# A change to a kernel

A Trainium2 kernel in raw Bass. Each change is traced through the code before it is run; then its result is given, and at the end why.

## The inputs

From the reference program:

~~~python
kernel_name = 'mk_perceiver_d4_seqx_r4_d57b8e'
~~~

The reference program's inputs, by name, type and shape:

~~~text
x: float32 [1, 128, 256]
ctx_1024: float32 [1, 12544, 256]
fside_SxS2_0: float32 [128, 12544]
fside_BxS2_0: float32 [1, 12544]
mask_BxS2_ik0: int32 [1, 12544]
mask_Bx1x1xS2_fk0: float32 [1, 1, 1, 12544]
L0_xattn_q_w: float32 [256, 256]
L0_xattn_q_b: float32 [256]
L0_xattn_k_w: float32 [256, 256]
L0_xattn_k_b: float32 [256]
L0_xattn_v_w: float32 [256, 256]
L0_xattn_v_b: float32 [256]
L0_attn_Wq: float32 [256, 256]
L0_attn_bq: float32 [256]
L0_attn_Wk: float32 [256, 256]
L0_attn_bk: float32 [256]
L0_attn_Wv: float32 [256, 256]
L0_attn_bv: float32 [256]
L0_ffn_Wg: float32 [256, 16]
L0_ffn_bg: float32 [16]
L0_ffn_w1: float32 [16, 256, 256]
L0_ffn_b1: float32 [16, 1]
L0_ffn_w2: float32 [16, 256, 256]
L0_ffn_b2: float32 [16, 1]
L0_ffn_w3: float32 [16, 256, 256]
L0_ffn_b3: float32 [16, 1]
L1_xattn_Wk: float32 [256, 256]
L1_xattn_bk: float32 [256]
L1_xattn_Wv: float32 [256, 256]
L1_xattn_bv: float32 [256]
L1_xattn_Wq: float32 [256, 256]
L1_xattn_bq: float32 [256]
L1_xattn_Wo: float32 [256, 256]
L1_xattn_bo: float32 [256]
L1_attn_Wq: float32 [256, 256]
L1_attn_Wk: float32 [256, 256]
L1_attn_Wv: float32 [256, 256]
L1_attn_Wb: float32 [256, 4]
L1_attn_conv_q_w: float32 [256, 4]
L1_attn_conv_k_w: float32 [256, 4]
L1_attn_conv_v_w: float32 [256, 4]
L1_attn_ms_w3: float32 [256, 3]
L1_attn_ms_w15: float32 [256, 15]
L1_attn_ms_w31: float32 [256, 31]
L1_attn_kernel_mix_w: float32 [192, 64]
L1_attn_channel_mixer_w: float32 [256, 256]
L1_attn_fusion_w1: float32 [268, 512]
L1_attn_fusion_b1: float32 [512]
L1_attn_fusion_w2: float32 [512, 12]
L1_attn_fusion_b2: float32 [12]
L1_attn_o_norm_w: float32 [64]
L1_attn_Wo: float32 [256, 256]
L1_ffn_gate_w: float32 [256, 8]
L1_ffn_w1: float32 [8, 256, 512]
L1_ffn_b1: float32 [8, 512]
L1_ffn_ln1_g: float32 [8, 512]
L1_ffn_ln1_b: float32 [8, 512]
L1_ffn_w2: float32 [8, 512, 256]
L1_ffn_b2: float32 [8, 256]
L1_ffn_ln_g: float32 [256]
L1_ffn_ln_b: float32 [256]
L2_xattn_wq: float32 [256, 256]
L2_xattn_bq: float32 [256]
L2_xattn_wk: float32 [256, 256]
L2_xattn_bk: float32 [256]
L2_xattn_wv: float32 [256, 256]
L2_xattn_bv: float32 [256]
L2_xattn_wo: float32 [256, 256]
L2_xattn_bo: float32 [256]
L2_attn_W: float32 [256, 768]
L2_ffn_w1: float32 [256, 1024]
L2_ffn_b1: float32 [1024]
L2_ffn_w2: float32 [1024, 256]
L2_ffn_b2: float32 [256]
L3_xattn_Wq: float32 [256, 256]
L3_xattn_bq: float32 [256]
L3_xattn_Wk: float32 [256, 256]
L3_xattn_bk: float32 [256]
L3_xattn_Wv: float32 [256, 256]
L3_xattn_bv: float32 [256]
L3_xattn_Wo: float32 [256, 256]
L3_xattn_bo: float32 [256]
L3_attn_ln_w: float32 [256]
L3_attn_ln_b: float32 [256]
L3_attn_w_qkv: float32 [768, 256]
L3_attn_w_out: float32 [256, 256]
L3_ffn_centroids: float32 [8, 256]
L3_ffn_ln_g: float32 [8, 256]
L3_ffn_ln_b: float32 [8, 256]
L3_ffn_w1: float32 [8, 1024, 256]
L3_ffn_b1: float32 [8, 1024]
L3_ffn_w2: float32 [8, 256, 1024]
L3_ffn_b2: float32 [8, 256]
~~~

## The kernel

This version passes the check below. Parts that the changes do not touch are left out, as marked.

~~~python
from contextlib import ExitStack
import numpy as np
import concourse.bass as bass
from concourse import mybir
F32 = mybir.dt.float32
I32 = mybir.dt.int32
F32R = mybir.dt.float32r
ALU = mybir.AluOpType
ACT = mybir.ActivationFunctionType
AX = mybir.AxisListType.X
P = 128
D = 256
DC = D // P
NKEYS = 12544
# ... lines 15 to 18 left out
class Module:
    def __init__(self, nc, name):
        self.nc, self.name, self.stack, self.sems = nc, name, ExitStack(), {}
    def sb(self, name, shape, dtype=F32):
        return self.stack.enter_context(self.nc.sbuf_tensor(f"{self.name}_{name}", shape, dtype))
    def ps(self, name, shape=(P, 512), dtype=F32):
        return self.stack.enter_context(self.nc.psum_tensor(f"{self.name}_{name}", list(shape), dtype))
    def sem(self, name):
        if name not in self.sems:
            self.sems[name] = self.nc.alloc_semaphore(f"{self.name}_{name}")
        return self.sems[name]
# ... lines 30 to 50 left out
def cross_attention(nc, st, name, w, mask_kind):
    m = Module(nc, name)
    sb, ps, sem = m.sb, m.ps, m.sem
# ... lines 54 to 59 left out
    xnT = sb("xnT", [P, DC, P])
# ... lines 61 to 94 left out
    p_proj, p_oT = ps("p_proj"), ps("p_oT")
    HIGH, LOW = 0, 1
    PRODUCTS = ((HIGH, HIGH), (HIGH, LOW), (LOW, HIGH))
# ... lines 98 to 129 left out
    with nc.Block() as block:
        @block.sync
        def _(e):
            ctx_dram = w["ctxT"].rearrange("(c p) n -> p c n", p=P)
            def load(b, odd):
# ... lines 135 to 142 left out
                if mask_kind:
                    if late:
                        e.wait_ge(sem("mask_made"), b - 1)
                    src = w["mask"]
# ... lines 147 to 219 left out
        def _(e):
# ... lines 221 to 224 left out
            def project(b, odd, part, half=None):
# ... lines 226 to 233 left out
                steps = [(a, c, c == 0 and a == PRODUCTS[0], c == DC - 1 and a == PRODUCTS[-1])
# ... lines 235 to 346 left out
                i.then_inc(sem("out_made"), 1)
        @block.scalar
        def _(e):
            e.wait_ge(sem("stats"), 2)
            e.activation(rstd[:, 0:1], rstd[:, 1:2], ACT.Sqrt).then_inc(sem("root"), 1)
            def copy_proj(b, odd, part):
                nk = keys(b)
                e.wait_ge(sem("projected"), b * 4 + part + 1)
                if part < 2:
                    e.activation(kT[:, odd, HIGH, part, 0:nk], p_proj[:, 0:nk], ACT.Identity,
                                 bias=bias_k[:, part:part + 1]).then_inc(sem("k_high"), 1)
# ... lines 358 to 367 left out
            def body(b, odd):
                first, last = isinstance(b, int) and b == 0, isinstance(b, int) and b == LAST
                nk = keys(b)
                for h in range(HX):
# ... lines 372 to 374 left out
                    e.activation(prob[:, h % P_RING, 0:nk], p_s[h % S_RING][:, 0:nk], ACT.Exp,
                                 bias=neg_max[:, odd, h:h + 1]).then_inc(sem("exped"), 1)
# ... lines 377 to 408 left out
        def _(e):
# ... lines 410 to 423 left out
            def k_low(b, odd, part):
                nk = keys(b)
                e.wait_ge(sem("k_high"), b * 2 + part + 1)
                e.scalar_tensor_tensor(kT[:, odd, LOW, part, 0:nk], p_proj[:, 0:nk], bias_k[:, part:part + 1],
                                       kT[:, odd, HIGH, part, 0:nk].bitcast(F32), ALU.add,
                                       ALU.subtract).then_inc(sem("proj_copied"), 1)
# ... lines 430 to 518 left out
            if has_wo:
# ... lines 520 to 523 left out
                e.wait_ge(sem("out_made"), 1)
# ... lines 525 to 531 left out
NB = NKEYS // KB2
QUADS = 4
SLOTS = 8
WAVES = 16
LAG = 7
RING = 3
# ... lines 538 to 541 left out
PRODUCTS = ((HIGH, HIGH), (HIGH, LOW), (LOW, HIGH))
def cross_attention_turned(nc, st, name, w, mask_kind):
    m = Module(nc, name)
    sb, ps, sem = m.sb, m.ps, m.sem
# ... lines 546 to 552 left out
    xnT = sb("xnT", [P, DC, P])
# ... lines 554 to 559 left out
    ones = sb("ones", [2, P])
# ... lines 561 to 585 left out
    p_proj, p_oT = ps("p_proj"), ps("p_oT")
# ... lines 587 to 606 left out
    with nc.Block() as block:
        @block.sync
        def _(e):
# ... lines 610 to 617 left out
            def stack(b):
                odd = b % 2
                if b >= 2:
                    e.wait_ge(sem("s_made"), s_done(s_at((b - 2) * WAVES + 15, 1)))
# ... lines 622 to 668 left out
        def _(e):
            e.memset(ones[:], 1.0).then_inc(sem("ones_made"), 1)
            e.wait_ge(sem("ones_made"), 1)
            e.tensor_scalar(minus[:], ones[:], -1.0, None, ALU.mult).then_inc(sem("minus_made"), 1)
# ... lines 673 to 676 left out
            else:
                e.nop().then_inc(sem("nat_set"), 1)
# ... lines 679 to 683 left out
            def make_mask():
                e.wait_ge(sem("mask_loaded"), 16)
                if mask_kind == "int":
                    e.tensor_scalar(mask[:], raw[:], 0.0, -BIG, ALU.is_gt, ALU.mult).then_inc(sem("mask_split"), 1)
# ... lines 688 to 692 left out
                e.tensor_tensor(mask_part[:, LOW], mask[:], mask_part[:, HIGH].bitcast(F32), ALU.subtract).then_inc(sem("mask_split"), 1)
            def split_ctx(b):
# ... lines 695 to 700 left out
                e.tensor_tensor(ctx_part[:, odd, LOW], ctx[:], ctx_part[:, odd, HIGH].bitcast(F32),
                                ALU.subtract).then_inc(sem("ctx_split"), 1)
# ... lines 703 to 705 left out
            def take_step(b):
# ... lines 707 to 709 left out
                e.tensor_tensor(step[:], tops[:, b % 2, :, 2], top[:, b % 2], ALU.subtract).then_inc(sem("stepped"), 1)
# ... lines 711 to 728 left out
        def _(e):
            def project(b, i, bank):
                odd = b % 2
                steps = [(a, c, c == 0 and a == PRODUCTS[0], c == DC - 1 and a == PRODUCTS[-1])
                         for a in PRODUCTS for c in range(DC)]
                if i < 4:
                    part, half = i // 2, i % 2
# ... lines 736 to 752 left out
            def maxima(g, r):
                b, j, half = g // WAVES, g // 4 % 4, g % 4 // 2
# ... lines 755 to 764 left out
            def scores(u):
                b, half = u // WAVES, u % 4 // 2
# ... lines 767 to 784 left out
            def values(k):
                q, half = k // 2, k % 2
# ... lines 787 to 817 left out
            e.matmul(s_bank[1][:, 0:D], ones[0:1, :], bias_q[:], start=False, stop=True).then_inc(sem("q_made"), 1)
# ... lines 819 to 850 left out
            if has_wo:
# ... lines 852 to 859 left out
                mm.then_inc(sem("out_made"), 1)
        @block.scalar
        def _(e):
            def evacuate(b, i, bank):
                e.wait_ge(sem("projected"), b * ITEMS + i + 1)
                if i < 4:
                    part, half = i // 2, i % 2
                    if i == 0 and b >= 2:
                        for j in range(QUADS):
                            e.wait_ge(sem(f"k_stacked_{b % 2}_{j}"), b // 2 * 6 * 16)
                    e.activation(kT[:, b % 2, HIGH, part, half * HALF:(half + 1) * HALF], bank[:, 0:HALF], ACT.Identity,
                                 bias=bias_k[:, part:part + 1]).then_inc(sem("k_high"), 1)
                else:
                    tt = v_tiles(i)
                    if i == 4 and b >= 2:
                        e.wait_ge(sem("valued"), 8 * (b - 1))
                    e.activation(v[:, b % 2, tt[0]:tt[0] + len(tt), :, 0:HD],
                                 bank[:, 0:len(tt) * D].rearrange("p (t h d) -> p t h d", t=len(tt), h=HX),
                                 ACT.Copy).then_inc(sem("v_made"), 1)
            def exps(u, r):
                k, half = u // 2, u % 4 // 2
# ... lines 881 to 909 left out
            for i, bank in enumerate([p_proj] + m_bank):
                evacuate(0, i, bank)
# ... lines 912 to 914 left out
            for i, bank in enumerate([s_bank[2], p_oT, s_bank[0], p_proj]):
                evacuate(0, 4 + i, bank)
            for g in range(LAST_G):
# ... lines 918 to 921 left out
                if u % WAVES == 2 and u > 2:
                    copy_out(u // WAVES - 1)
                if g % 2 == 1 and g // WAVES + 1 < NB:
                    evacuate(g // WAVES + 1, g % WAVES // 2, p_proj)
                if g % 4 == 1 and 0 <= g // 4 - 1 < NB * QUADS:
                    copy_q(g // 4 - 1)
                if g % WAVES == 4 and g > 4 and g // WAVES - 1 < NB:
                    rise(g // WAVES - 1)
        @block.vector
        def _(e):
            def k_low(b, i, bank):
                part, keys = i // 2, slice(i % 2 * HALF, (i % 2 + 1) * HALF)
                e.wait_ge(sem("k_high"), 4 * b + i + 1)
                e.scalar_tensor_tensor(kT[:, b % 2, LOW, part, keys], bank[:, 0:HALF], bias_k[:, part:part + 1],
                                       kT[:, b % 2, HIGH, part, keys].bitcast(F32), ALU.add, ALU.subtract).then_inc(sem("k_split"), 1)
# ... lines 937 to 944 left out
            e.tensor_scalar(xn[:], x[:], mean_var[:, 0:1], rstd[:, 1:2], ALU.subtract, ALU.mult).then_inc(sem("normed"), 1)
            e.wait_ge(sem("xn_turned"), 1)
            e.tensor_copy(xnT[:].rearrange("p c n -> p (c n)"), s_bank[0][:, 0:D]).then_inc(sem("xnT_copied"), 1)
            e.wait_ge(sem("k_weights_high"), 1)
            e.tensor_tensor(wk_part[:, LOW], wk, wk_part[:, HIGH].bitcast(F32), ALU.subtract).then_inc(sem("k_weights_split"), 1)
            e.wait_ge(sem("ctx_0_high"), 1)
            e.tensor_tensor(ctx_part[:, 0, LOW], ctx[:], ctx_part[:, 0, HIGH].bitcast(F32), ALU.subtract).then_inc(sem("ctx_0_split"), 1)
            e.wait_ge(sem("v_weights_high"), 1)
            e.tensor_tensor(wv_part[:, LOW], wv, wv_part[:, HIGH].bitcast(F32), ALU.subtract).then_inc(sem("v_weights_split"), 1)
            e.wait_ge(sem("k_bias"), 16)
            for i, bank in enumerate([p_proj] + m_bank):
                k_low(0, i, bank)
# ... lines 957 to 962 left out
            e.scalar_tensor_tensor(heads[:, :, 2 * HD:3 * HD].bitcast(F32R), made, float(HD) ** -0.5, heads[:, :, 0:HD],
                                   ALU.mult, ALU.subtract).then_inc(sem("nat_filled"), 1)
# ... lines 965 to 967 left out
            def top_of(g, r):
                b, half = g // WAVES, g % 4 // 2
                n, h = m_at(g, r), g // 4 % 4 * 4 + g % 2 * 2 + r
                e.wait_ge(sem("m_made"), m_done(n))
                e.tensor_reduce(tops[:, b % 2, h, half:half + 1], m_bank[n % RING][:, 0:HALF], AX,
# ... lines 973 to 984 left out
            def split_top(q):
# ... lines 986 to 994 left out
                e.tensor_tensor(columns(q, LOW).bitcast(F32R), t, columns(q, HIGH), ALU.subtract).then_inc(sem("raised"), 1)
            def accumulate(b):
                n = m_o_at(b)
                e.wait_ge(sem("m_made"), m_done(n))
                e.wait_ge(sem("scaled"), b + 1)
                a = acc[:, :, 0:HD + 1]
                e.tensor_tensor(a, a, m_bank[n % RING][:].rearrange("p (h d) -> p h d", h=HX)[:, :, 0:HD + 1],
                                ALU.add).then_inc(sem("m_free"), 1)
            for g in range(LAST_G):
# ... lines 1004 to 1009 stand in the diff
                    top_of(g, 1)
                if g % 4 == 0 and 0 < g <= WAVE_END:
# ... lines 1012 to 1019 stand in the diff
            for p in range(2):
                e.tensor_tensor(o[:, p * P:(p + 1) * P].rearrange("q (j r d) -> q j r d", j=4, r=2),
                                acc[:].rearrange("q (j p r) d -> q p j r d", j=4, p=2)[:, p, :, :, 0:HD],
                                rsum[:].rearrange("q (j p r) -> q p j r", j=4, p=2)[:, p].unsqueeze(3).broadcast_to([P, 4, 2, HD]),
                                ALU.mult).then_inc(sem("rsum"), 1)
            e.wait_ge(sem("rsum"), 3)
            e.wait_ge(sem("out_weights"), 48 if has_wo else 16)
            e.tensor_tensor(o[:], o[:], bias_v[:], ALU.add).then_inc(sem("o_final"), 1)
            e.wait_ge(sem("o_final"), 1)
            if has_wo:
# ... lines 1030 to 1033 left out
                e.wait_ge(sem("out_made"), 1)
                e.tensor_tensor(x[:], x[:], p_proj[:, 0:D], ALU.add)
# ... lines 1036 to 1040 left out
    def link(i):
        count[0] += 1
        i.then_inc(sem, 1)
        e.wait_ge(sem, count[0])
# ... lines 1045 to 1047 left out
def norm_vector(e, m, link, tag, scratch, src, out, eps=1e-5):
    stats, mean_var, rstd = scratch
    link(e.bn_stats(stats[:], src))
# ... lines 1051 to 1054 left out
    e.tensor_scalar(out, src, mean_var[:, 0:1], rstd[:, 1:2], ALU.subtract, ALU.mult).then_inc(m.sem(f"{tag}_normed"), 1)
# ... lines 1056 to 1059 left out
def turn_chunks(e, ident, bank, src, chunks=DC):
    for c in range(chunks):
        i = e.transpose(bank[:, c * P:(c + 1) * P], src[:, c * P:(c + 1) * P], ident[:])
# ... lines 1063 to 1073 left out
def chunked(w):
    return w.rearrange("(c p) n -> p c n", p=P)
def one_head_attention(nc, st, name, w, kind):
    m = Module(nc, name)
    sb, ps, sem = m.sb, m.ps, m.sem
    x, ident = st["x"], st["ident"]
    columns = kind == "columns"
    scale = float(D) ** -0.5
    scratch = norm_scratch(m, "ln")
    xn, xnT = sb("xn", [P, D]), sb("xnT", [P, DC, P])
# ... lines 1084 to 1090 left out
    p_x, p_q, p_k, p_v, p_s, p_t, p_o = (ps(n) for n in ("p_x", "p_q", "p_k", "p_v", "p_s", "p_t", "p_o"))
    loads = [(wq, chunked(w["wq"])), (wk, chunked(w["wk"])), (wv, chunked(w["wv"])), (mask, w["mask"])]
    if columns:
        loads += [(bq, w["bq"]), (bk, w["bk"]), (bv, w["bv"])]
    with nc.Block() as block:
        @block.sync
        def _(e):
            for t, src in loads:
                e.dma_start(t[:], src).then_inc(sem("weights"), 16)
        @block.tensor
        def _(e):
# ... lines 1102 to 1104 left out
            e.wait_ge(sem("weights"), 16 * len(loads))
            project_turned(e, p_q, wq, xnT)
            project_turned(e, p_k, wk, xnT).then_inc(sem("qk_made"), 1)
            project_rows(e, p_v[:, 0:D], xnT, wv).then_inc(sem("v_made"), 1)
# ... lines 1109 to 1123 left out
            e.matmul(p_o[:, 0:D], probs_by_key[:], v[:], start=True, stop=True).then_inc(sem("out_made"), 1)
        @block.scalar
        def _(e):
            norm_scalar(e, m, "ln", scratch)
            e.wait_ge(sem("qk_made"), 1)
            e.wait_ge(sem("weights"), 16 * len(loads))
            for c in range(DC):
                part = p_k[:, c * P:(c + 1) * P]
                i = e.activation(kT[:, c, :], part, ACT.Identity, bias=bk[:, c:c + 1]) if columns else \
# ... lines 1133 to 1138 left out
            e.activation(prob[:], s[:], ACT.Exp, bias=low[:, 0:1], accum_out=total[:]).then_inc(sem("exped"), 1)
        @block.vector
        def _(e):
# ... lines 1142 to 1144 left out
            e.tensor_copy(xnT[:].rearrange("p c n -> p (c n)"), p_x[:, 0:D]).then_inc(sem("xnT_copied"), 1)
            e.wait_ge(sem("qk_made"), 1)
            e.wait_ge(sem("weights"), 16 * len(loads))
# ... lines 1148 to 1166 left out
            if columns:
                e.tensor_scalar(prob[:], prob[:], inv[:, 0:1], None, ALU.mult).then_inc(sem("prob_scaled"), 1)
                e.wait_ge(sem("out_made"), 1)
                e.tensor_tensor(x[:], x[:], p_o[:, 0:D], ALU.add)
            else:
                e.wait_ge(sem("prob_turned"), 1)
                e.tensor_copy(probT[:], p_t[:, 0:P]).then_inc(sem("probT_copied"), 1)
                e.wait_ge(sem("out_made"), 1)
                e.scalar_tensor_tensor(x[:], p_o[:, 0:D], inv[:, 0:1], x[:], ALU.mult, ALU.add)
    m.end()
def token_choice_experts(nc, st, name, w):
    m = Module(nc, name)
    sb, ps, sem = m.sb, m.ps, m.sem
    x, ident = st["x"], st["ident"]
    E, K, RING = 16, 64, 8
    scratch = norm_scratch(m, "ln")
    xn, xnT = sb("xn", [P, D]), sb("xnT", [P, DC, P])
    wg, bg = sb("wg", [P, DC, E]), sb("bg", [E, 1])
    b12, b3 = sb("b12", [P, 2, E]), sb("b3", [E, 1])
    w1, w2, w3 = (sb(n, [P, RING, DC, D]) for n in ("w1", "w2", "w3"))
    logits = sb("logits", [E, P])
    top, low, total, inv = (sb(n, [E, 1]) for n in ("top", "low", "total", "inv"))
    prob, left, taken, best = sb("prob", [E, P]), sb("left", [E, P]), sb("taken", [E, P]), sb("best", [E, 8])
# ... lines 1190 to 1193 left out
    with nc.Block() as block:
        @block.sync
        def _(e):
            for t, src in ((wg, chunked(w["wg"])), (bg, w["bg"]), (b12, w["b12"]), (b3, w["b3"])):
                e.dma_start(t[:], src).then_inc(sem("gate_weights"), 16)
            for x_ in range(E):
                if x_ >= RING:
                    e.wait_ge(sem("y_made"), x_ - RING + 1)
                for t, src in ((w1, w["w1"]), (w2, w["w2"]), (w3, w["w3"])):
                    e.dma_start(t[:, x_ % RING, :, :], chunked(src[x_])).then_inc(sem(f"expert_loaded_{x_ % RING}"), 16)
        @block.tensor
        def _(e):
# ... lines 1206 to 1212 left out
            def layers(x_, k):
                r = x_ % 2
                if k == 1:
# ... lines 1216 to 1218 left out
                    project_turned(e, p_h1[r], w1[:, x_ % RING], xnT).then_inc(sem("h1_made"), 1)
                if k == 2:
# ... lines 1221 to 1223 left out
                    project_turned(e, p_h2[r], w2[:, x_ % RING], h1[:, r]).then_inc(sem("h2_made"), 1)
# ... lines 1225 to 1241 left out
        def _(e):
            norm_scalar(e, m, "ln", scratch)
            e.wait_ge(sem("low"), 1)
            e.activation(prob[:], logits[:], ACT.Exp, bias=low[:, 0:1], accum_out=total[:]).then_inc(sem("exped"), 1)
            for x_ in range(E):
# ... lines 1247 to 1250 left out
                e.activation(h1[:, x_ % 2].rearrange("p c n -> p (c n)"), p_h1[x_ % 2][:, 0:D], ACT.Relu,
                             bias=b12[:, 0, x_:x_ + 1]).then_inc(sem("h1_done"), 1)
# ... lines 1253 to 1255 left out
                e.activation(h2[:, x_ % 2].rearrange("p c n -> p (c n)"), p_h2[x_ % 2][:, 0:D], ACT.Relu,
                             bias=b12[:, 1, x_:x_ + 1]).then_inc(sem("h2_done"), 1)
        @block.vector
        def _(e):
# ... lines 1260 to 1262 left out
            e.tensor_copy(xnT[:].rearrange("p c n -> p (c n)"), p_w[:, 0:D]).then_inc(sem("xnT_copied"), 1)
# ... lines 1264 to 1271 left out
            for k in range(K // 8):
                src = prob if k == 0 else left
# ... lines 1274 to 1276 left out
            e.tensor_tensor(taken[:], prob[:], left[:], ALU.mult).then_inc(sem("taken"), 1)
# ... lines 1278 to 1287 left out
def top_two_experts(nc, st, name, w):
    m = Module(nc, name)
    sb, ps, sem = m.sb, m.ps, m.sem
    x, ident = st["x"], st["ident"]
    E, H = 8, 512
    HC = H // P
    scratch, scratch2 = norm_scratch(m, "ln"), norm_scratch(m, "out")
    xn, xnT = sb("xn", [P, D]), sb("xnT", [P, DC, P])
    gate = sb("gate", [P, DC, E])
    w1 = sb("w1", [P, E, DC, H])
    w2 = sb("w2", [P, E, HC, D])
    b1 = sb("b1", [1, E, H])
    g1, b1n = sb("g1", [P, E, HC]), sb("b1n", [P, E, HC])
    b2 = sb("b2", [E, D])
    out_g, out_b = sb("out_g", [P, D]), sb("out_b", [P, D])
    ones = sb("ones", [1, P])
    logits, total, inv, low = sb("logits", [P, E]), sb("total", [P, 1]), sb("inv", [P, 1]), sb("low", [P, 1])
    gates, best, wanted = sb("gates", [P, 2 * E]), sb("best", [P, 8]), sb("wanted", [P, 8])
    left, chosen, weight = sb("left", [P, 2 * E]), sb("chosen", [P, E]), sb("weight", [P, E])
# ... lines 1307 to 1312 left out
    p_h, p_t, p_y = ([ps(f"{n}{i}") for i in range(2)] for n in ("p_h", "p_t", "p_y"))
    with nc.Block() as block:
        @block.sync
        def _(e):
            small = ((gate, chunked(w["gate"])), (b1, w["b1"]), (g1, w["g1"]), (b1n, w["b1n"]), (b2, w["b2"]),
                     (out_g, w["out_g"]), (out_b, w["out_b"]))
            for t, src in small:
                e.dma_start(t[:], src).then_inc(sem("small_weights"), 16)
            for x_ in range(E):
                e.dma_start(w1[:, x_], chunked(w["w1"][x_])).then_inc(sem(f"w1_loaded_{x_}"), 16)
            for x_ in range(E):
                e.dma_start(w2[:, x_], chunked(w["w2"][x_])).then_inc(sem(f"w2_loaded_{x_}"), 16)
        @block.gpsimd
        def _(e):
            e.memset(ones[:], 1.0).then_inc(sem("constants"), 1)
# ... lines 1328 to 1332 left out
        def _(e):
# ... lines 1334 to 1337 left out
            project_rows(e, p_g[:, 0:E], xnT, gate).then_inc(sem("gated"), 1)
            e.wait_ge(sem("constants"), 1 + E + 8)
            for x_ in range(E):
                e.wait_ge(sem(f"w1_loaded_{x_}"), 16)
# ... lines 1342 to 1346 left out
                i.then_inc(sem("h_made"), 1)
# ... lines 1348 to 1350 left out
            e.matmul(p_g[:, 0:D], weightT[:], b2[:], start=True, stop=True).then_inc(sem("b2_made"), 1)
            def second(x_):
# ... lines 1353 to 1356 left out
                project_rows(e, p_y[x_ % 2][:, 0:D], a[:, x_ % 2], w2[:, x_], HC).then_inc(sem("y_made"), 1)
# ... lines 1358 to 1366 left out
        def _(e):
            norm_scalar(e, m, "ln", scratch)
            e.wait_ge(sem("low"), 1)
            e.activation(gates[:, 0:E], logits[:], ACT.Exp, bias=low[:, 0:1], accum_out=total[:]).then_inc(sem("exped"), 1)
            for x_ in range(E):
                e.wait_ge(sem("h_made"), x_ + 1)
                e.copy(h[:, x_], p_h[x_ % 2][:]).then_inc(sem("h_copied"), 1)
# ... lines 1374 to 1376 left out
            for x_ in range(E):
# ... lines 1378 to 1380 left out
                for c in range(HC):
                    i = e.activation(a[:, x_ % 2, c, :], p_t[x_ % 2][:, c * P:(c + 1) * P], ACT.Gelu,
                                     bias=b1n[:, x_, c:c + 1], scale=g1[:, x_, c:c + 1])
# ... lines 1384 to 1386 left out
        def _(e):
# ... lines 1388 to 1390 left out
            e.tensor_copy(xnT[:].rearrange("p c n -> p (c n)"), p_x[:, 0:D]).then_inc(sem("xnT_copied"), 1)
# ... lines 1392 to 1420 left out
            for x_ in range(E):
                e.tensor_scalar(h[:, x_], h[:, x_], mean_var[:, x_, 0:1], rstd[:, 1, x_:x_ + 1],
                                ALU.subtract, ALU.mult).then_inc(sem("h_normed"), 1)
# ... lines 1424 to 1439 left out
def delta_rule_attention(nc, st, name, w):
    m = Module(nc, name)
    sb, ps, sem = m.sb, m.ps, m.sem
    x, ident = st["x"], st["ident"]
    NH, HW = 4, 64
    LEVELS = 7
    H2 = 2 * D
    HC = H2 // P
    G = 3 * NH
    scratch = norm_scratch(m, "ln")
    xn, xnT = sb("xn", [P, D]), sb("xnT", [P, DC, P])
# ... lines 1451 to 1495 left out
    def half(h):
        return slice(HW * (h % 2), HW * (h % 2) + HW), h // 2
    with nc.Block() as block:
        @block.sync
        def _(e):
            for n, (t, src) in enumerate(loads):
                e.dma_start(t, src).then_inc(sem("first_weights" if n < first_loads else "weights"), 16)
# ... lines 1503 to 1507 left out
        def _(e):
# ... lines 1509 to 1512 left out
            for i in range(3):
                project_turned(e, bank[1 + i], wqkv[:, i], xnT).then_inc(sem("qkv_made"), 1)
            project_rows(e, bank[0][:, 0:NH], xnT, wb).then_inc(sem("beta_made"), 1)
# ... lines 1516 to 1521 left out
            for n, (src, b) in enumerate(((nat[:, 1], 1), (kb[:], 2), (nat[:, 0], 3))):
                e.wait_ge(sem("rows_ready"), n + 1)
                turn_chunks(e, ident, bank[b], src.rearrange("p a b -> p (a b)")).then_inc(sem("rows_turned"), 1)
# ... lines 1525 to 1548 left out
            e.wait_ge(sem("weights"), ALL)
            e.wait_ge(sem("ms_made"), 1)
            for unit in range(12):
                h, j, scale, chunk, side = unit // 3, unit % 3, unit // 4, unit // 2 % 2, unit % 2
# ... lines 1553 to 1576 left out
            project_rows(e, bank[2][:, 0:D], oT, wo).then_inc(sem("out_made"), 1)
        @block.scalar
        def _(e):
# ... lines 1580 to 1591 left out
            for n, (dst, b) in enumerate(((kT, 1), (kbT, 2), (qT, 3))):
                e.wait_ge(sem("rows_turned"), n + 1)
                e.copy(flat(dst), bank[b][:, 0:D]).then_inc(sem("turned_copied"), 1)
# ... lines 1595 to 1599 left out
            e.wait_ge(sem("weights"), ALL)
# ... lines 1601 to 1608 left out
        def _(e):
# ... lines 1610 to 1612 left out
            e.tensor_copy(flat(xnT), bank[0][:, 0:D]).then_inc(sem("xnT_copied"), 1)
            e.wait_ge(sem("first_weights"), FIRST)
            for i in range(3):
                e.wait_ge(sem("pre_copied"), i + 1)
                for j in range(4):
                    for c in range(DC):
                        src, tap, dst = pre[:, i, c, j:j + P], short[:, i, c, j:j + 1], conv[:, i, c, :]
                        t = e.tensor_scalar(dst, src, tap, None, ALU.mult) if j == 0 else \
                            e.scalar_tensor_tensor(dst, src, tap, dst, ALU.mult, ALU.add)
# ... lines 1622 to 1628 left out
                e.nop().then_inc(sem("convolved"), 1)
# ... lines 1630 to 1643 left out
            e.nop().then_inc(sem("branch_copied"), 1)
# ... lines 1645 to 1648 left out
            e.nop().then_inc(sem("rows_ready"), 1)
# ... lines 1650 to 1653 left out
            e.nop().then_inc(sem("rows_ready"), 1)
            e.wait_ge(sem("weights"), ALL)
            for n, (dst, out) in enumerate(((AT, 2), (locT, 6))):
                e.wait_ge(sem("products"), n + 1)
                for odd in range(2):
                    d = dst[:, odd:NH:2, :]
# ... lines 1660 to 1669 left out
            def convolve(first, last):
                for k in range(first, min(last, len(every_tap))):
                    s, j = every_tap[k]
                    at = LEAD - (TAPS[s] - 1) + j
                    for c in range(DC):
                        src, tap, dst = vpad[:, c, at:at + P], taps[s][:, c, j:j + 1], ms[:, s, c, :]
                        i = e.tensor_scalar(dst, src, tap, None, ALU.mult) if j == 0 else \
                            e.scalar_tensor_tensor(dst, src, tap, dst, ALU.mult, ALU.add)
                        i.then_inc(sem("ms_taps"), 1)
                    e.wait_ge(sem("ms_taps"), 2 * (k + 1))
            def quarter(level):
                link(e.tensor_tensor(BT[:, level % 2], AT[:], below[:, level, :].unsqueeze(1).broadcast_to([P, NH, P]), ALU.mult))
            quarter(0)
            for level in range(LEVELS):
                e.nop().then_inc(sem("B_masked"), 1)
# ... lines 1685 to 1688 left out
                if level + 1 < LEVELS:
                    quarter(level + 1)
# ... lines 1691 to 1693 left out
                link(e.tensor_tensor(flat(X), flat(X), bank[1][:], ALU.subtract))
                link(e.tensor_tensor(flat(XT), flat(XT), bank[0][:], ALU.subtract))
                e.nop().then_inc(sem("X_updated"), 1)
            e.nop().then_inc(sem("ms_made"), 1)
# ... lines 1698 to 1705 left out
            e.nop().then_inc(sem("means_made"), 1)
# ... lines 1707 to 1711 left out
            e.tensor_tensor(lg[:], lg[:], mx[:].unsqueeze(2).broadcast_to([P, NH, 3]), ALU.subtract).then_inc(sem("lg_shifted"), 1)
# ... lines 1713 to 1731 left out
            e.tensor_copy(flat(oT), bank[1][:, 0:D]).then_inc(sem("oT_copied"), 1)
            e.wait_ge(sem("out_made"), 1)
            e.tensor_tensor(x[:], x[:], bank[2][:, 0:D], ALU.add)
    m.end()
STEP = 256.0
MAGIC = 1.5 * 2.0 ** 23
def rounded_ffn(nc, st, name, w):
    m = Module(nc, name)
# ... lines 1740 to 1819 stand in the diff
    sb, ps, sem = m.sb, m.ps, m.sem
    x, ident = st["x"], st["ident"]
    NH, HW = 4, 64
    scratch, scratch2 = norm_scratch(m, "ln"), norm_scratch(m, "ln2")
    xn, xa, xaT = sb("xn", [P, D]), sb("xa", [P, D]), sb("xaT", [P, DC, P])
    ln_w, ln_b = sb("ln_w", [P, D]), sb("ln_b", [P, D])
    wqkv, wo = sb("wqkv", [P, DC, 3 * D]), sb("wo", [P, DC, D])
    cos, sin = sb("cos", [P, HW]), sb("sin", [P, HW])
# ... lines 1828 to 1836 left out
    p_x, p_qk, p_v, p_t, p_o = (ps(n) for n in ("p_x", "p_qk", "p_v", "p_t", "p_o"))
    p_s = [ps(f"p_s{i}") for i in range(2)]
    loads = ((ln_w, w["ln_w"]), (ln_b, w["ln_b"]), (wqkv, chunked(w["wqkv"])), (wo, chunked(w["wo"])),
             (cos, w["cos"]), (sin, w["sin"]), (mask, w["mask"]))
    with nc.Block() as block:
        @block.sync
        def _(e):
            for t, src in loads:
                e.dma_start(t[:], src).then_inc(sem("weights"), 16)
        @block.tensor
        def _(e):
# ... lines 1848 to 1855 left out
            for h in range(NH):
                r = slice(HW * (h % 2), HW * (h % 2) + HW)
# ... lines 1858 to 1866 left out
            for h in range(NH):
                i = e.matmul(p_o[:, h * HW:(h + 1) * HW], probT[:, h, :], v[:, h * HW:(h + 1) * HW], start=True, stop=True)
# ... lines 1869 to 1872 left out
            project_rows(e, p_v[:, 0:D], oT, wo).then_inc(sem("out_made"), 1)
        @block.scalar
        def _(e):
# ... lines 1876 to 1880 left out
            for h in range(NH):
                e.activation(prob[:, h, :], s[:, h, :], ACT.Exp, bias=low[:, h:h + 1],
                             accum_out=total[:, h:h + 1]).then_inc(sem("exped"), 1)
        @block.vector
        def _(e):
# ... lines 1886 to 1890 left out
            e.wait_ge(sem("weights"), 16 * len(loads))
# ... lines 1892 to 1898 left out
            H = HW // 2
            link(e.tensor_tensor(turn[:, :, 0:H], qk[:, :, H:HW], over(sin, 0, H), ALU.mult))
            link(e.tensor_tensor(turn[:, :, H:HW], qk[:, :, 0:H], over(sin, H, HW), ALU.mult))
# ... lines 1902 to 1916 left out
            e.tensor_tensor(o[:], p_o[:, 0:D].rearrange("p (h d) -> p h d", h=NH),
# ... lines 1918 to 1921 left out
            e.wait_ge(sem("out_made"), 1)
            e.tensor_tensor(x[:], x[:], p_v[:, 0:D], ALU.add)
    m.end()
def nearest_expert(nc, st, name, w):
    m = Module(nc, name)
    sb, ps, sem = m.sb, m.ps, m.sem
    x, ident = st["x"], st["ident"]
    E, F, RING = 8, 1024, 4
    FC = F // P
    scratch, scratch2 = norm_scratch(m, "ln"), norm_scratch(m, "ln2")
    xn, xnT, xh, xhT = sb("xn", [P, D]), sb("xnT", [P, DC, P]), sb("xh", [P, D]), sb("xhT", [P, DC, P])
    cent = sb("cent", [P, DC, E])
    g, b = sb("g", [P, E, DC]), sb("b", [P, E, DC])
    b1, b2 = sb("b1", [P, E, FC]), sb("b2", [E, D])
    w1, w2 = sb("w1", [P, RING, DC, F]), sb("w2", [P, RING, FC, D])
    aff, best = sb("aff", [P, 2 * E]), sb("best", [P, 8])
    wanted, left, one = sb("wanted", [P, 8]), sb("left", [P, 2 * E]), sb("one", [P, E])
# ... lines 1939 to 1942 left out
    p_h = [ps(f"p_h{i}", [P, F]) for i in range(2)]
    p_y = [ps(f"p_y{i}") for i in range(2)]
    small = ((cent, chunked(w["cent"])), (g, w["g"]), (b, w["b"]), (b1, w["b1"]), (b2, w["b2"]))
    with nc.Block() as block:
        @block.sync
        def _(e):
            for t, src in small:
                e.dma_start(t[:], src).then_inc(sem("small_weights"), 16)
            for x_ in range(E):
                if x_ >= RING:
                    e.wait_ge(sem("y_made"), x_ - RING + 1)
                e.dma_start(w1[:, x_ % RING], chunked(w["w1"][x_])).then_inc(sem(f"expert_loaded_{x_ % RING}"), 16)
                e.dma_start(w2[:, x_ % RING], chunked(w["w2"][x_])).then_inc(sem(f"expert_loaded_{x_ % RING}"), 16)
        @block.tensor
        def _(e):
# ... lines 1958 to 1961 left out
            project_rows(e, p_g[:, 0:E], xnT, cent).then_inc(sem("aff_made"), 1)
            e.wait_ge(sem("ln2_normed"), 1)
            turn_chunks(e, ident, p_x, xh).then_inc(sem("xh_turned"), 1)
            def first(x_):
# ... lines 1966 to 1970 left out
                project_turned(e, p_h[x_ % 2], w1[:, x_ % RING], xe[:, x_ % 2], FC).then_inc(sem("h_made"), 1)
            def second(x_):
# ... lines 1973 to 1976 left out
                project_rows(e, p_y[x_ % 2][:, 0:D], h[:, x_ % 2], w2[:, x_ % RING], FC).then_inc(sem("y_made"), 1)
            for n in range(E + 1):
                if n < E:
                    first(n)
                if n == 1:
# ... lines 1982 to 1984 left out
                    e.matmul(p_g[:, 0:D], weightT[:], b2[:], start=True, stop=True).then_inc(sem("b2_made"), 1)
# ... lines 1986 to 1994 left out
        def _(e):
# ... lines 1996 to 2000 left out
            for x_ in range(E):
                e.wait_ge(sem("h_made"), x_ + 1)
# ... lines 2003 to 2008 left out
        def _(e):
# ... lines 2010 to 2012 left out
            e.tensor_copy(xnT[:].rearrange("p c n -> p (c n)"), p_x[:, 0:D]).then_inc(sem("xnT_copied"), 1)
# ... lines 2014 to 2017 left out
            def affine(x_):
                if x_ >= 2:
                    e.wait_ge(sem("h_made"), x_ - 1)
# ... lines 2021 to 2048 left out
            for x_ in range(E):
                e.wait_ge(sem("h_made"), x_ + 1)
# ... lines 2051 to 2062 left out
def build(nc, a, modules=None):
# ... lines 2064 to 2097 left out
    def L0_ffn():
        token_choice_experts(nc, st, "L0f", {"wg": a["L0_ffn_Wg"], "bg": a["L0_ffn_bg"], "b12": a["L0_ffn_b12"],
                             "b3": a["L0_ffn_b3"], "w1": a["L0_ffn_w1"], "w2": a["L0_ffn_w2"], "w3": a["L0_ffn_w3"]})
# ... lines 2101 to 2106 left out
    def L1_ffn():
        top_two_experts(nc, st, "L1f", {"gate": a["L1_ffn_gate_w"], "w1": a["L1_ffn_w1"], "b1": a["L1_ffn_b1"],
                        "g1": a["L1_ffn_ln1_g"], "b1n": a["L1_ffn_ln1_b"], "w2": a["L1_ffn_w2"],
                        "b2": a["L1_ffn_b2"], "out_g": a["L1_ffn_ln_g"], "out_b": a["L1_ffn_ln_b"]})
    def L2_ffn():
        rounded_ffn(nc, st, "L2f", {n: a[f"L2_ffn_{n}"] for n in ("w1", "b1", "w2", "b2")})
# ... lines 2113 to 2116 left out
    def L3_ffn():
        nearest_expert(nc, st, "L3f", {"cent": a["L3_ffn_centroids"], "g": a["L3_ffn_ln_g"], "b": a["L3_ffn_ln_b"],
                       "w1": a["L3_ffn_w1"], "b1": a["L3_ffn_b1"], "w2": a["L3_ffn_w2"], "b2": a["L3_ffn_b2"]})
# ... lines 2120 to 2131 left out
def lay_out(inputs):
    a = {n: np.asarray(v) for n, v in inputs.items()}
    col = lambda v: np.ascontiguousarray(v.reshape(-1, P).T)
    row = lambda v: np.ascontiguousarray(np.broadcast_to(v.reshape(1, -1), (P, v.size)))
    T = lambda v: np.ascontiguousarray(np.swapaxes(v, -1, -2))
# ... lines 2137 to 2145 left out
    for n in ("L0_xattn_k_b", "L1_xattn_bk", "L2_xattn_bk", "L3_xattn_bk"):
        out[n] = col(a[n])
# ... lines 2148 to 2160 left out
    for n in ("L0_attn_bq", "L0_attn_bk", "L1_attn_fusion_b1"):
        out[n] = col(a[n])
# ... lines 2163 to 2167 left out
        out[n] = per_expert(a[n])
    channels = lambda v: v.reshape(DC, P, -1).transpose(1, 0, 2)
    out["L1_attn_short"] = np.stack([channels(a[f"L1_attn_conv_{n}_w"]) for n in "qkv"], axis=1)
    for n in (3, 15, 31):
        out[f"L1_attn_ms{n}"] = channels(a[f"L1_attn_ms_w{n}"])
    mix = a["L1_attn_kernel_mix_w"].reshape(3, 64, 64).transpose(1, 0, 2)
    out["L1_attn_mix"] = np.zeros((P, 2, 3, 64), np.float32)
    out["L1_attn_mix"][:64, 0], out["L1_attn_mix"][64:, 1] = mix, mix
# ... lines 2176 to 2182 stand in the diff
    gap = i[:, None] - i[None, :]
    out["c_window"] = np.where((gap >= 0) & (gap < 32), 0.0, -BIG).astype(np.float32)
    out["c_below"] = np.stack([((i[None, :] // (2 * s) == i[:, None] // (2 * s)) & (i[None, :] % (2 * s) >= s)
                                & (i[:, None] % (2 * s) < s)) for s in (1, 2, 4, 8, 16, 32, 64)],
                              axis=1).astype(np.float32)
    inv = (1.0 / 10000.0 ** (np.arange(0, 64, 2, dtype=np.float32) / 64)).astype(np.float32)
    angle = i.astype(np.float32)[:, None] * np.concatenate([inv, inv])[None, :]
    out["c_cos"] = np.cos(angle).astype(np.float32)
# ... lines 2191 to 2205 left out
~~~

## The check

Each version is built for the chip and then run in the instruction-level simulator with its race detector on. The run must end, and the outputs must be finite and agree with the reference within bounds. A version can fail by a data race, a semaphore race, a deadlock, NaN or inf, wrong values, a read of memory that it has not written, or a refusal by the build. The simulator fills memory that was never written with NaN and refuses most reads of bytes that still belong to an earlier tile.

## Change 1, to the kernel above

~~~diff
--- before.py
+++ after.py
@@ -1004,6 +1004,8 @@
                 u = g - LAG
                 if g < WAVE_END:
                     top_of(g, 0)
+                if g % 2 == 0 and g // WAVES + 1 < NB and 0 < g % WAVES <= 8:
+                    k_low(g // WAVES + 1, g % WAVES // 2 - 1, p_proj)
                 if g % 4 == 0 and 0 < g <= WAVE_END:
                     raise_top(g // 4 - 1)
                 if g < WAVE_END:
@@ -1012,8 +1014,6 @@
                     split_top(g // 4 - 1)
                 if u % WAVES == 4 and u > 4:
                     accumulate(u // WAVES - 1)
-                if g % 2 == 0 and g // WAVES + 1 < NB and 0 < g % WAVES <= 8:
-                    k_low(g // WAVES + 1, g % WAVES // 2 - 1, p_proj)
             e.wait_ge(sem("m_free"), m_done(m_o_at(NB - 1)))
             e.reciprocal(rsum[:], acc[:, :, HD]).then_inc(sem("rsum"), 1)
             e.wait_ge(sem("rsum"), 1)
@@ -1740,80 +1740,106 @@
     sb, ps, sem = m.sb, m.ps, m.sem
     x, ident = st["x"], st["ident"]
     F = 1024
-    FC = F // P
+    FC, H = F // P, F // 2
     scratch = norm_scratch(m, "ln")
     xn, xnT = sb("xn", [P, D]), sb("xnT", [P, DC, P])
     w1, w2 = sb("w1", [P, DC, F]), sb("w2", [P, FC, D])
-    b1, b2 = sb("b1", [1, F]), sb("b2", [1, D])
-    ones = sb("ones", [1, P])
-    h, c, left, frac = sb("h", [P, F]), sb("c", [P, F]), sb("left", [P, 2, F]), sb("frac", [P, F])
-    y, flag = sb("y", [P, 2, F]), sb("flag", [P, F])
+    b1, b1_steps, b2 = sb("b1", [P, FC]), sb("b1_steps", [P, FC]), sb("b2", [1, D])
+    steps = sb("steps", [1, P])
+    quarter, warm = sb("quarter", [P, 1]), sb("warm", [P, 1])
+    h, c, away, above = (sb(n, [P, 2, H]) for n in ("h", "c", "away", "above"))
+    piece = sb("piece", [P, 2, H])
+    y = sb("y", [P, 2, 2, H])
     hT = sb("hT", [P, FC, P])
     out = sb("out", [P, D])
     p_x, p_o = ps("p_x"), ps("p_o")
-    p_h = ps("p_h", [P, F])
+    p_h = [ps(f"p_h{i}", [P, 2 * P]) for i in range(4)]
     with nc.Block() as block:
         @block.sync
         def _(e):
-            for t, src in ((w1, chunked(w["w1"])), (w2, chunked(w["w2"])), (b1, w["b1"]), (b2, w["b2"])):
-                e.dma_start(t[:], src).then_inc(sem("weights"), 16)
+            e.dma_start(b1[:], w["b1"]).then_inc(sem("b1_loaded"), 16)
+            for half in range(2):
+                e.dma_start(w1[:, :, half * H:(half + 1) * H],
+                            chunked(w["w1"])[:, :, half * H:(half + 1) * H]).then_inc(sem(f"w1_loaded_{half}"), 16)
+            e.dma_start(w2[:], chunked(w["w2"])).then_inc(sem("w2_loaded"), 16)
+            e.dma_start(b2[:], w["b2"]).then_inc(sem("w2_loaded"), 16)
         @block.gpsimd
         def _(e):
-            e.memset(ones[:], 1.0).then_inc(sem("ones"), 1)
+            e.memset(quarter[:], 0.25).then_inc(sem("quarter"), 1)
+            e.memset(steps[:], STEP).then_inc(sem("steps"), 1)
+            e.wait_ge(sem("b1_loaded"), 16)
+            e.tensor_scalar(b1_steps[:], b1[:], STEP, None, ALU.mult).then_inc(sem("b1_scaled"), 1)
         @block.tensor
         def _(e):
             e.wait_ge(sem("ln_normed"), 1)
             turn_chunks(e, ident, p_x, xn).then_inc(sem("xn_turned"), 1)
             e.wait_ge(sem("xnT_copied"), 1)
-            e.wait_ge(sem("weights"), 64)
-            e.wait_ge(sem("ones"), 1)
-            for fc in range(FC):
-                f = slice(fc * P, (fc + 1) * P)
-                for k in range(DC):
-                    e.matmul(p_h[:, f], w1[:, k, f], xnT[:, k, :], start=k == 0, stop=False)
-                i = e.matmul(p_h[:, f], b1[:, f], ones[:], start=False, stop=True)
-            i.then_inc(sem("h_made"), 1)
-            e.wait_ge(sem("h_done"), 1)
-            for fc in range(FC):
-                e.matmul(p_o[:, 0:D], hT[:, fc, :], w2[:, fc, :], start=fc == 0, stop=False)
-            e.matmul(p_o[:, 0:D], ones[:], b2[:], start=False, stop=True).then_inc(sem("out_made"), 1)
+            for pair in range(4):
+                if pair % 2 == 0:
+                    e.wait_ge(sem(f"w1_loaded_{pair // 2}"), 16)
+                for n in range(2):
+                    f = slice((2 * pair + n) * P, (2 * pair + n + 1) * P)
+                    for k in range(DC):
+                        i = e.matmul(p_h[pair][:, n * P:(n + 1) * P], w1[:, k, f], xnT[:, k, :], start=k == 0, stop=k == DC - 1)
+                i.then_inc(sem("h_made"), 1)
+            e.wait_ge(sem("w2_loaded"), 32)
+            for half in range(2):
+                e.wait_ge(sem("h_done"), half + 1)
+                for fc in range(half * 4, half * 4 + 4):
+                    e.matmul(p_o[:, 0:D], hT[:, fc, :], w2[:, fc, :], start=fc == 0, stop=False)
+            e.wait_ge(sem("steps"), 1)
+            e.matmul(p_o[:, 0:D], steps[:], b2[:], start=False, stop=True).then_inc(sem("out_made"), 1)
         @block.scalar
         def _(e):
             norm_scalar(e, m, "ln", scratch)
-            for k in range(2):
-                e.wait_ge(sem("piece_ends"), k + 1)
-                e.activation(y[:, k, :], left[:, k, :], ACT.Gelu).then_inc(sem("gelus"), 1)
+            e.wait_ge(sem("quarter"), 1)
+            e.activation(warm[:], quarter[:], ACT.Gelu).then_inc(sem("warmed"), 1)
+            e.wait_ge(sem("b1_scaled"), 1)
+            def evacuate(pair):
+                e.wait_ge(sem("h_made"), pair + 1)
+                for n in range(2):
+                    fc = 2 * pair + n
+                    e.activation(h[:, fc // 4, fc % 4 * P:(fc % 4 + 1) * P], p_h[pair][:, n * P:(n + 1) * P], ACT.Identity,
+                                 bias=b1_steps[:, fc:fc + 1], scale=STEP).then_inc(sem("h_out"), 1)
+            def ends(half):
+                e.wait_ge(sem("pieces"), half + 1)
+                e.activation(y[:, half, 0], piece[:, half], ACT.Gelu, scale=0.25).then_inc(sem("ends"), 1)
+                e.activation(y[:, half, 1], piece[:, half], ACT.Gelu, bias=quarter[:], scale=0.25).then_inc(sem("ends"), 1)
+            evacuate(0)
+            evacuate(1)
+            evacuate(2)
+            ends(0)
+            evacuate(3)
+            ends(1)
         @block.vector
         def _(e):
             link = chain(e, sem("vector_chain"))
             norm_vector(e, m, link, "ln", scratch, x[:], xn[:])
             e.wait_ge(sem("xn_turned"), 1)
             e.tensor_copy(xnT[:].rearrange("p c n -> p (c n)"), p_x[:, 0:D]).then_inc(sem("xnT_copied"), 1)
-            def rounded(dst, src):
-                link(e.tensor_scalar(dst, src, STEP, MAGIC, ALU.mult, ALU.add))
-                link(e.tensor_scalar(dst, dst, MAGIC, 1.0 / STEP, ALU.subtract, ALU.mult))
-            e.wait_ge(sem("h_made"), 1)
-            rounded(h[:], p_h[:])
-            link(e.tensor_scalar(c[:], h[:], -4.0, 4.0, ALU.max, ALU.min))
-            link(e.tensor_scalar(frac[:], c[:], 4.0, -63.0 / 128, ALU.mult, ALU.add))
-            link(e.tensor_scalar(frac[:], frac[:], MAGIC, MAGIC, ALU.add, ALU.subtract))
-            e.tensor_scalar(left[:, 0, :], frac[:], 0.25, None, ALU.mult).then_inc(sem("piece_ends"), 1)
-            e.wait_ge(sem("piece_ends"), 1)
-            e.tensor_scalar(left[:, 1, :], left[:, 0, :], 0.25, None, ALU.add).then_inc(sem("piece_ends"), 1)
-            link(e.tensor_tensor(frac[:], c[:], left[:, 0, :], ALU.subtract))
-            e.wait_ge(sem("gelus"), 2)
-            link(e.tensor_tensor(y[:, 1, :], y[:, 1, :], y[:, 0, :], ALU.subtract))
-            link(e.scalar_tensor_tensor(y[:, 1, :], frac[:], 4.0, y[:, 1, :], ALU.mult, ALU.mult))
-            link(e.tensor_tensor(y[:, 0, :], y[:, 0, :], y[:, 1, :], ALU.add))
-            link(e.scalar_tensor_tensor(flag[:], h[:], -4.0, y[:, 0, :], ALU.is_ge, ALU.mult))
-            link(e.scalar_tensor_tensor(flag[:], h[:], 4.0, flag[:], ALU.is_le, ALU.mult))
-            link(e.scalar_tensor_tensor(c[:], h[:], 4.0, h[:], ALU.is_gt, ALU.mult))
-            link(e.tensor_tensor(c[:], c[:], flag[:], ALU.add))
-            rounded(hT[:].rearrange("p c n -> p (c n)"), c[:])
-            e.nop().then_inc(sem("h_done"), 1)
+            for half in range(2):
+                hh, cc, pc, aw, ab = h[:, half], c[:, half], piece[:, half], away[:, half], above[:, half]
+                y0, y1 = y[:, half, 0], y[:, half, 1]
+                e.wait_ge(sem("h_out"), 4 * half + 4)
+                link(e.tensor_scalar(hh, hh, MAGIC, MAGIC, ALU.add, ALU.subtract))
+                link(e.tensor_scalar(cc, hh, -4.0 * STEP, 4.0 * STEP, ALU.max, ALU.min))
+                link(e.tensor_scalar(pc, cc, 4.0 / STEP, -63.0 / 128, ALU.mult, ALU.add))
+                e.tensor_scalar(pc, pc, MAGIC, MAGIC, ALU.add, ALU.subtract).then_inc(sem("pieces"), 1)
+                e.tensor_scalar(ab, hh, 4.0 * STEP, 0.0, ALU.subtract, ALU.max).then_inc(sem("above"), 1)
+                e.wait_ge(sem("pieces"), half + 1)
+                e.scalar_tensor_tensor(aw, pc, -STEP / 4, cc, ALU.mult, ALU.add).then_inc(sem("away"), 1)
+                e.wait_ge(sem("ends"), 2 * half + 2)
+                link(e.tensor_tensor(y1, y1, y0, ALU.subtract))
+                e.wait_ge(sem("away"), half + 1)
+                link(e.scalar_tensor_tensor(y1, aw, 4.0 / STEP, y1, ALU.mult, ALU.mult))
+                link(e.tensor_tensor(y0, y0, y1, ALU.add))
+                e.wait_ge(sem("above"), half + 1)
+                link(e.scalar_tensor_tensor(y0, y0, STEP, ab, ALU.mult, ALU.add))
+                e.tensor_scalar(hT[:, half * 4:half * 4 + 4].rearrange("p c n -> p (c n)"), y0, MAGIC, MAGIC,
+                                ALU.add, ALU.subtract).then_inc(sem("h_done"), 1)
             e.wait_ge(sem("out_made"), 1)
-            rounded(out[:], p_o[:, 0:D])
-            e.tensor_tensor(x[:], x[:], out[:], ALU.add)
+            link(e.tensor_scalar(out[:], p_o[:, 0:D], MAGIC, MAGIC, ALU.add, ALU.subtract))
+            e.scalar_tensor_tensor(x[:], out[:], 1.0 / STEP, x[:], ALU.mult, ALU.add)
     m.end()
 def window_attention(nc, st, name, w):
     m = Module(nc, name)
@@ -2176,7 +2202,7 @@
     out["L0_ffn_bg"] = a["L0_ffn_bg"].reshape(16, 1)
     out["L0_ffn_b12"] = np.broadcast_to(np.stack([a["L0_ffn_b1"][:, 0], a["L0_ffn_b2"][:, 0]])[None], (P, 2, 16))
     out["L1_ffn_b1"] = a["L1_ffn_b1"][None]
-    out["L2_ffn_b1"], out["L2_ffn_b2"] = a["L2_ffn_b1"][None], a["L2_ffn_b2"][None]
+    out["L2_ffn_b1"], out["L2_ffn_b2"] = col(a["L2_ffn_b1"]), a["L2_ffn_b2"][None]
     i = np.arange(P)
     out["c_after"] = np.where(i[None, :] >= i[:, None], 0.0, -BIG).astype(np.float32)
     out["c_upper"] = (i[None, :] >= i[:, None]).astype(np.float32)
~~~

### Trace

1. The diff, in order.
   - Vector loop of `cross_attention_turned`: `k_low(..., p_proj)` moves from the end of trip g to just after `top_of(g, 0)`. It touches `kT`, `p_proj`, `k_high`, `k_split`.
   - `rounded_ffn` allocations: `b1` becomes [128, 8]. New are `b1_steps`, `steps`, `quarter`, `warm`, `away`, `above`, `piece` and four `p_h` of [128, 256].
   - Sync: `w1` arrives in two halves, with semaphores `b1_loaded`, `w1_loaded_0/1`, `w2_loaded`.
   - GpSimd: two memsets and a scaled bias.
   - Tensor: four pairs into `p_h`, then `p_o` in halves.
   - Scalar: evacuation with scale and bias, and two Gelus per half.
   - Vector: rounding in units of 1/256, in halves.
   - `lay_out`: `L2_ffn_b1` becomes `col(...)`.

2. Can the moved `k_low` deadlock? It waits `k_high >= 4 * b + i + 1`. Scalar issues `evacuate(g // WAVES + 1, g % WAVES // 2, p_proj)` on odd g.
   - At g=2 Vector needs block 1, i=0, which is `k_high` 5. The prologue's four key evacuations give 4, and Scalar's trip g=1 gives the fifth.
   - At g=4 it needs i=1, from Scalar's trip 3. There `u = -4`, and `copy_q(0)` comes only at trip 5, so the delayed `raise_top(0)` is not needed yet.
   - At g=8 it needs i=3, from trip 7, where u=0. That requires quad 0, raised at Vector trip 4.
   - At g=24 trip 23 has u=16 and needs quad 4, raised at trip 20.
   - At g=20 trip 19 has u=12 and needs quad 3, raised and split at trip 16.

   Every such dependence lands on an earlier Vector trip.

3. Does delaying `top_of(g, 1)` starve the ring of three maxima banks? Counting two maxima per g, slot 2g+1 reuses slot 2g-2, which `top_of(g-1, 0)` released. Slot 2g reuses 2g-3, released by trip g-2. Output slots also enter through `m_o_at`, but `accumulate` runs at u % 16 == 4, so g % 16 == 11, an odd trip without `k_low`. The Tensor loop and the bodies of `m_at` and `project` are left out, so their exact interleaving cannot be traced. Nothing printed makes Scalar's trip g-1 need the second maximum of trip g.

4. Is the moved read still ordered? Scalar writes `kT` HIGH and increments `k_high`. Vector reads the same `p_proj` only afterwards, so the two readers of the bank do not overlap. `k_split` has the same order and values, and `m_free` is not touched by `k_low`.

5. Loads. `b1_loaded`, `w1_loaded_0` and `w1_loaded_1` each serve one DMA and are awaited at 16. `w2_loaded` serves two and is awaited at its total, 32, so a partial count from one transfer cannot satisfy it. Tensor waits half 0 before pair 0 and half 1 before pair 2. Pairs 0 and 1 read columns 0:512, and pairs 2 and 3 read 512:1024.

6. Bias layout. `col` gives `b1[p, fc]` = element fc*128+p, matching output partition p of block fc. GpSimd waits 16, writes `b1_steps` and increments `b1_scaled`. Scalar waits that before the first evacuation. `quarter` is awaited before `warm`, and `steps` before the closing matmul, whose operands are [1,128] and [1,256] with K=1.

7. Scalar and Tensor counts. Each pair increments `h_made` once, and each evacuation increments `h_out` twice. Vector's half 0 waits 4, meaning pairs 0 and 1 and blocks 0..3. Half 1 waits 8. `ends(0)` stands after `evacuate(2)`, which needs pair 2 only, and pair 2 needs a DMA rather than Vector. `evacuate(3)` needs pair 3. No cycle forms. `h_done` reaches 1 and 2 for `p_o`'s two halves.

8. Do PSUM accesses collide? Scalar reads `p_h[0]` while Tensor writes `p_h[1]`. The Trainium skill's PSUM page says engines must be kept apart by bank and quadrant, even at disjoint columns. Each tensor is 256*4 = 1024 bytes, half of a 2048-byte bank. If raw allocation packs by bytes, `p_h[0]` and `p_h[1]` share a bank and nothing orders the read against the write. If each allocation starts a bank, 2+4 = 6 banks are used, under 8. Printed lines do not show the allocator's rounding, so this suspicion stays open. Every other PSUM tensor printed fills whole banks and gives no evidence.

9. Accumulation bits. In `p_h[pair]` the second group starts after the first has finished. `start` clears bits and not data, so columns 0:128 survive. `p_o` has a single start at fc=0 and continues through the bias matmul.

10. Vector hazards per half. `hh`, `cc` and `pc` are chained by `link`. The in-place `pc` increments `pieces`, and `aw` waits `half + 1`. `ab` reads linked `hh`. `y1` and `y0` wait `ends` 2, then 4. `aw` and `ab` are awaited before use, and the last `link` covers `y0` before `hT`. Scalar's Gelus and Vector's `aw` both only read `piece`. The halves are disjoint, so `evacuate(2)` cannot overwrite half 0.

11. Values. `hh` = round(256h). The clamp is ±1024, and `pc` = round(cc/64 - 63/128) is the floor of cc/64 on integers.
    - Example cc=100: 1.5625-0.492 = 1.07 gives 1, `aw` = 36, fraction 36/64.
    - Above: cc=1024 gives `pc` 16 and `aw` 0, and 256*gelu(4) is about 1023.97. Adding hh-1024 rounds to hh.
    - Below: 256*gelu(-4) is about -0.03, which rounds to 0, as the old flag did.

    `hT` is in steps and the bias is 256*b2, so `p_o` is 256 times the output. The final 1/STEP restores it.

12. Operands and space. GpSimd touches only SBUF. Working buffers fall from 32 KiB to 28 KiB per partition. Every new tile that is read is written first, and `warm` is never read.

13. Weighing. Ordering, counts and arithmetic close. The riskiest new access is Scalar's read of `p_h[pair]` beside Tensor's write of the next pair. The `h_made` wait closes the data dependence, while bank separation rests on allocation not printed. A pass is the likelier forecast, with a bank conflict as the main alternative.

Verdict before the run: it passes the check (chance of passing: 66 in 100).

### Result

The version passed the check.

## Why change 1 passed

A near version failed with a semaphore race:

~~~text
SemaphoreRace: PE (I-24336) waits for semaphore $102 L2f_w1_loaded >= 16, which can be met by SP (I-24319) (incremented it to 16) and also by SP (I-24320) (incremented it to 32): on hardware the wait may pass after either.
~~~

From that version to this one:

~~~diff
--- before.py
+++ after.py
@@ -1761,5 +1761,5 @@
             for half in range(2):
                 e.dma_start(w1[:, :, half * H:(half + 1) * H],
-                            chunked(w["w1"])[:, :, half * H:(half + 1) * H]).then_inc(sem("w1_loaded"), 16)
+                            chunked(w["w1"])[:, :, half * H:(half + 1) * H]).then_inc(sem(f"w1_loaded_{half}"), 16)
             e.dma_start(w2[:], chunked(w["w2"])).then_inc(sem("w2_loaded"), 16)
             e.dma_start(b2[:], w["b2"]).then_inc(sem("w2_loaded"), 16)
@@ -1777,5 +1777,5 @@
             for pair in range(4):
                 if pair % 2 == 0:
-                    e.wait_ge(sem("w1_loaded"), 16 * (pair // 2 + 1))
+                    e.wait_ge(sem(f"w1_loaded_{pair // 2}"), 16)
                 for n in range(2):
                     f = slice((2 * pair + n) * P, (2 * pair + n + 1) * P)
~~~

The easiest place to break was the split load of `w1` in `rounded_ffn`. Both halves are issued back to back from the sync engine, with nothing between them, and Tensor starts on columns 0:512 before it needs columns 512:1024.

In this version each half has its own semaphore, `sem(f"w1_loaded_{half}")`. Tensor waits for 16 on `w1_loaded_0` before pair 0 and 16 on `w1_loaded_1` before pair 2. Only one DMA can meet each wait.

The near version put both halves on `w1_loaded` and waited for `16 * (pair // 2 + 1)`, so 16 and then 32. Its message names the wait for 16, "which can be met by SP (I-24319)" and "also by SP (I-24320)".

The deciding rule is in the message and agrees with the Trainium skill's page on DMA. Up to 16 engines finish independently, so two DMAs in flight on one semaphore can together fill a count of 16 before the first has landed. The first matmuls could then read stale columns of `w1`; that is not run on a chip.

`w2_loaded` also serves two DMAs, but its only wait is for the total, 32, which needs both. The final wait of the near version, for 32, was sound for the same reason.

The trace in hindsight. The forecast was right. Step 5 decided it: one DMA for each of `w1_loaded_0` and `w1_loaded_1`, and a wait for the full 32 on `w2_loaded`. Step 3 rested on left-out lines (the Tensor loop, `m_at`, `project`), and step 8 left open how PSUM tensors of 1024 bytes are placed. The pass shows that this schedule built and ran with no race or bank conflict reported; it does not print the bank map and settles nothing about the chip. Step 13 ranked the PSUM access as riskiest, while the near version's fault lay in the load of step 5, which the trace had closed correctly.

To carry over. When one DMA is split so that a consumer can start on the first part, check that a wait for part of the count cannot be met by increments of the other transfer; a semaphore shared by transfers that may be in flight together is sound only when the wait needs the total of all of them, except those whose increments are ordered after the wait or after the increments that the wait counts.
